# A change to a kernel

A Trainium2 kernel in raw Bass. Each change is traced through the code before it is run; then its result is given, and at the end why.

## The inputs

From the reference program:

~~~python
kernel_name = 'mk_seq_preln_d1_jaxref_r8_30298d'
_drawn_inputs = setup_inputs
def setup_inputs(seed: int=0):
    np.random.seed(seed)
    _w = jnp.asarray
    def _L0_attn_setup():
        import jax, jax.numpy as jnp
        import numpy as np
        D_MODEL = 128
        N_HEADS = 16
        D_HEAD = D_MODEL // N_HEADS
        B, L = (2, 256)
        key = jax.random.key(seed)
        ks = jax.random.split(key, 9)
        s = 1.0 / np.sqrt(D_MODEL)
        inp = {'x': jax.random.normal(ks[0], (B, L, D_MODEL), dtype=jnp.float32)}
        for i, name in enumerate(['wq', 'wk', 'wv', 'wo']):
            inp[name + '_w'] = jax.random.normal(ks[1 + 2 * i], (D_MODEL, D_MODEL), dtype=jnp.float32) * s
            inp[name + '_b'] = jax.random.normal(ks[2 + 2 * i], (D_MODEL,), dtype=jnp.float32) * 0.01
        return inp
    _L0_attn_in = _L0_attn_setup()
    def _L0_ffn_setup():
        import jax, jax.numpy as jnp
        import numpy as np
        NUM_EXPERTS = 8
        TOP_K = 2
        key = jax.random.key(seed)
        ks = jax.random.split(key, 6)
        B, S, D, H, E = (4, 128, 128, 256, NUM_EXPERTS)
        x = jax.random.normal(ks[0], (B, S, D), dtype=jnp.float32)
        Wg = jax.random.normal(ks[1], (D, E), dtype=jnp.float32) * 0.02
        W1 = jax.random.normal(ks[2], (E, D, H), dtype=jnp.float32) * 0.02
        b1 = jax.random.normal(ks[3], (E, H), dtype=jnp.float32) * 0.02
        W2 = jax.random.normal(ks[4], (E, H, D), dtype=jnp.float32) * 0.02
        b2 = jax.random.normal(ks[5], (E, D), dtype=jnp.float32) * 0.02
        return {'x': x, 'Wg': Wg, 'W1': W1, 'b1': b1, 'W2': W2, 'b2': b2}
    _L0_ffn_in = _L0_ffn_setup()
    _d = {'L0_attn_x': _L0_attn_in['x'], 'L0_attn_wq_w': _L0_attn_in['wq_w'], 'L0_attn_wq_b': _L0_attn_in['wq_b'], 'L0_attn_wk_w': _L0_attn_in['wk_w'], 'L0_attn_wk_b': _L0_attn_in['wk_b'], 'L0_attn_wv_w': _L0_attn_in['wv_w'], 'L0_attn_wv_b': _L0_attn_in['wv_b'], 'L0_attn_wo_w': _L0_attn_in['wo_w'], 'L0_attn_wo_b': _L0_attn_in['wo_b'], 'L0_ffn_Wg': _L0_ffn_in['Wg'], 'L0_ffn_W1': _L0_ffn_in['W1'], 'L0_ffn_b1': _L0_ffn_in['b1'], 'L0_ffn_W2': _L0_ffn_in['W2'], 'L0_ffn_b2': _L0_ffn_in['b2']}
    _x0 = _d['L0_attn_x']
    _d['L0_attn_x'] = jax.random.normal(jax.random.fold_in(jax.random.key(seed), 1), (8, 512, 128), dtype=_x0.dtype)
    del _x0
    return _d
def setup_inputs(seed=0):
    import zlib
    import numpy as np
    out = dict(_drawn_inputs(seed))
    spreads = {}
    factors = {'L0_attn_wq_b': 5.877,
     'L0_attn_wk_b': 8.0,
     'L0_attn_wv_b': 8.0,
     'L0_attn_wo_b': 200.0,
     'L0_ffn_Wg': 21.42,
     'L0_ffn_W1': 24.238,
     'L0_ffn_b1': 178.831,
     'L0_ffn_W2': 8.0,
     'L0_ffn_b2': 200.0}
    for name, (base, spread) in spreads.items():
        noise = np.random.default_rng([zlib.crc32(name.encode()), seed]).standard_normal(out[name].shape)
        drawn = base * np.exp(spread * noise) if base else spread * noise
        out[name] = jnp.asarray(drawn.astype(out[name].dtype))
    for name, factor in factors.items():
        out[name] = (out[name] * factor).astype(out[name].dtype)
    return out
~~~

## The kernel

This version passes the check below. Parts that the changes do not touch are left out, as marked.

~~~python
from contextlib import ExitStack
import concourse.bass as bass
from concourse import mybir
ALU = mybir.AluOpType
ACT = mybir.ActivationFunctionType
AX_X = mybir.AxisListType.X
F32 = mybir.dt.float32
BF16 = mybir.dt.bfloat16
I32 = mybir.dt.int32
U32 = mybir.dt.uint32
P = 128
HEADS = 16
DH = P // HEADS
EPS = 1e-5
def wait(eng, sem, value, most=None):
    if isinstance(value, int):
        value = value if most is None else min(value, most)
        if value <= 0:
            return
    eng.wait_ge(sem, value)
def tile_slots(stages, n_tiles):
    lags = [lag for lag, _ in stages]
    for s in range(min(lags), n_tiles + max(lags)):
        for lag, stage in stages:
            if 0 <= s - lag < n_tiles:
                stage(s - lag)
def preln_linear_attention_moe(nc, x, w_qkv, b_qkv, w_o, b_o, w_gate, w1, b1, w2, b2, out):
    B, L, D = x.shape
    E, _, H = w1.shape
    T = L // P
    N = B * T
    TOKENS = N * P
    HC = H // P
# ... lines 34 to 54 stand in the diff
    AHEAD = [range(0, T), range(T, 2 * T), range(2 * T, N)]
    assert D == P and T == 4 and H == HC * P
    with ExitStack() as ctx:
        def sb(name, shape, dt=F32):
            return ctx.enter_context(nc.sbuf_tensor(name, shape, dt))
# ... lines 60 to 66 stand in the diff
        w2_at = sb("w2_at", [1, TABLE], I32)
        ident = sb("ident", [P, P])
        causal = sb("causal", [P, P])
        earlier = sb("earlier", [P, P], BF16)
# ... lines 71 to 80 stand in the diff
        bias_high = sb("bias_high", [P, 4 * D], BF16)
        bias_rest = sb("bias_rest", [P, 4 * D])
# ... lines 83 to 95 left out
        x_sb = sb("x_sb", [P, N * D])
        eps = sb("eps", [P, 1])
        first_log = sb("first_log", [P, 1])
        log1 = sb("log1", [P, N])
        log2 = sb("log2", [P, N])
# ... lines 101 to 107 stand in the diff
        qkv = sb("qkv", [P, QKV_RING, 3 * D])
        outer = sb("outer", [P, OUTER_RING, OUTER])
# ... lines 110 to 113 left out
        stats2 = sb("stats2", [P, N, 6])
        mv2 = sb("mv2", [P, N, 2])
        norm2 = sb("norm2", [P, N, 2])
        rows = sb("rows", [P, N, K, ROW])
# ... lines 118 to 120 left out
        expd = sb("expd", [P, T, E])
        gsum = sb("gsum", [P, T])
# ... lines 123 to 130 stand in the diff
        n_full = sb("n_full", [1, E])
        end_full = sb("end_full", [1, E])
        end_early = sb("end_early", [1, E + 1])
        n_early = sb("n_early", [1, E + 1])
        first_row = sb("first_row", [1, 1])
# ... lines 136 to 147 stand in the diff
        expert_f = sb("expert_f", [1, BLOCKS])
        xt = sb("xt", [P, G, ROW])
# ... lines 150 to 152 left out
        y_sb = sb("y_sb", [P, G, D])
        ps = ctx.enter_context(nc.psum_tensor("ps", [P, 8, 512], F32))
        ps_run = [ps[:, 2:4, :], ps[:, 4:6, :]]
        ps_qkv = ps[:, 0, 0:3 * D]
        ps_lg = ps[:, 0, 3 * D:3 * D + T * E].rearrange("p (t e) -> p t e", t=T)
        ps_state = ps[:, 1, 0:D]
        ps_expert = ps[:, 1, D:D + E]
        ps_T1 = ps[:, 6, 0:P]
        ps_qT = ps[:, 6, P:2 * P]
# ... lines 162 to 170 stand in the diff
        passed, fills, ident_done, masks_done, ids_done, consts = (
            sem("passed"), sem("fills"), sem("ident_done"), sem("masks_done"), sem("ids_done"), sem("consts"))
        x_in = [sem(f"x_in{b}") for b in range(B)]
        w_qkv_in, w_o_in, w_g_in, w_ffn = sem("w_qkv_in"), sem("w_o_in"), sem("w_g_in"), sem("w_ffn")
        bias_in, bias_step, bias_done = sem("bias_in"), sem("bias_step"), sem("bias_done")
        eps_done, first_done = sem("eps_done"), sem("first_done")
        stats_raw, stats_done, log1_done, rstd_done, norm_done = sem("stats_raw"), sem("stats_done"), sem("log1_done"), sem("rstd_done"), sem("norm_done")
        xn_done, T1_done, xnT_done = sem("xn_done"), sem("T1_done"), sem("xnT_done")
        qkv_mm, qkv_done, qT_mm, qT_done = sem("qkv_mm"), sem("qkv_done"), sem("qT_mm"), sem("qT_done")
        outer_done, run_done, kv_done, state_done = sem("outer_done"), sem("run_done"), sem("kv_done"), sem("state_done")
        prod_done, o_done, oT_mm, oT_done = sem("prod_done"), sem("o_done"), sem("oT_mm"), sem("oT_done")
        att_mm, x2_done = sem("att_mm"), sem("x2_done")
        stats2_raw, stats2_done, log2_done, rstd2_done, norm2_done = (
            sem("stats2_raw"), sem("stats2_done"), sem("log2_done"), sem("rstd2_done"), sem("norm2_done"))
# ... lines 185 to 210 stand in the diff
            return ap.rearrange("p (h a) -> p h a", h=HEADS)
        def bcast(ap):
# ... lines 213 to 221 stand in the diff
        def read(engine, numbers, most):
            return nc.values_load_multi_w_load_instructions(
                numbers, engines=[engine], min_val=0, max_val=most,
                skip_runtime_bounds_check_because="the table's steps bound them")[1]
        @block.sync
        def _(sp):
            def load_x(b):
                return sp.dma_start(x_sb[:, b * T * D:(b + 1) * T * D].rearrange("p (t d) -> p t d", t=T), x_t[b])
            load_x(0).then_inc(x_in[0], 16)
            sp.dma_start(wqkv_sb[:, :], w_qkv).then_inc(w_qkv_in, 16)
            load_x(1).then_inc(x_in[1], 16)
            sp.dma_start(wo_sb[:, :], w_o).then_inc(w_o_in, 16)
            for b in range(2, B):
                load_x(b).then_inc(x_in[b], 16)
            sp.dma_start(wg_sb[:, :], w_gate).then_inc(w_g_in, 16)
            sp.dma_start(w1_sb[:, :].rearrange("d (e h) -> d e h", e=E), w1.rearrange("e d h -> d e h")).then_inc(w_ffn, 16)
            sp.dma_start(b1_col[:, :], b1).then_inc(w_ffn, 16)
            for c in range(HC):
                sp.dma_start(w2_sb[:, c, :].rearrange("p (e d) -> p e d", e=E),
                             w2[:, c * P:(c + 1) * P, :].rearrange("e p d -> p e d")).then_inc(w_ffn, 16)
            sp.wait_ge(b2_step, 1)
            for part in range(3):
# ... lines 244 to 276 stand in the diff
            pool.wait_ge(fills, 1)
            pool.affine_select(out=ident[:, :], in_=ident[:, :], compare_op=ALU.not_equal, fill=1.0,
                               base=0, pattern=[[-1, P]], channel_multiplier=1).then_inc(ident_done, 1)
            pool.wait_ge(fills, N_FILLS)
            pool.affine_select(out=causal[:, :], in_=causal[:, :], compare_op=ALU.is_ge, fill=0.0,
                               base=0, pattern=[[1, P]], channel_multiplier=-1).then_inc(masks_done, 1)
            hm = heads(headmask[:, :])
            pool.affine_select(out=hm, in_=hm, compare_op=ALU.is_ge, fill=0.0,
                               base=0, pattern=[[-DH, HEADS], [0, DH]], channel_multiplier=1).then_inc(masks_done, 1)
            pool.affine_select(out=earlier[:, :], in_=earlier[:, :], compare_op=ALU.is_ge, fill=0.0,
                               base=-1, pattern=[[1, P]], channel_multiplier=-1).then_inc(consts, 1)
            pool.wait_ge(masks_done, 2)
            pool.affine_select(out=hm, in_=hm, compare_op=ALU.is_ge, fill=0.0,
# ... lines 290 to 301 stand in the diff
                k = heads(qkv[:, g % QKV_RING, D:2 * D]).unsqueeze(2).to_broadcast([P, HEADS, DH, DH])
                v = heads(qkv[:, g % QKV_RING, 2 * D:3 * D]).unsqueeze(3).to_broadcast([P, HEADS, DH, DH])
                pool.tensor_tensor(outer[:, g % OUTER_RING, :].rearrange("p (h b a) -> p h b a", h=HEADS, b=DH), k, v,
# ... lines 305 to 315 stand in the diff
                    pool.tensor_copy(b2_high[:, :], b2_rows[:, :]).then_inc(b2_step, 1)
                if g == 9:
                    pool.wait_ge(b2_step, 3)
                    pool.tensor_tensor(b2_rest[:, :], b2_rows[:, :], b2_high[:, :], ALU.subtract).then_inc(b2_step, 1)
# ... lines 320 to 322 left out
                if g == 11:
                    pool.wait_ge(b2_step, 5)
                    pool.tensor_tensor(b2_low[:, :], b2_rest[:, :], b2_middle[:, :], ALU.subtract).then_inc(b2_step, 1)
            def dispatch(g):
                wait(pool, slot_done, batches(g - g % T + T - 1))
                wait(pool, rows_done, g + 1)
                wait(pool, chosen_done, g + 1)
                apart(pool)
# ... lines 331 to 345 stand in the diff
            act.wait_ge(bias_step, 1)
            for part in range(3):
                act.dma_start(bias_bc[32 * part:32 * part + 1, 0:3 * D], b_qkv.rearrange("(one n) -> one n", one=1)).then_inc(bias_in, 16)
                act.dma_start(bias_bc[32 * part:32 * part + 1, 3 * D:4 * D], b_o.rearrange("(one n) -> one n", one=1)).then_inc(bias_in, 16)
# ... lines 350 to 390 left out
            def rows_out(g):
                wait(act, norm2_done, g + 1)
                wait(act, x2_done, g + 1)
                act.activation(rows[:, g, :, 0:D], tile(g).unsqueeze(1).to_broadcast([P, K, D]), ACT.Identity,
# ... lines 395 to 410 left out
            tile_slots([(10, variance_log2), (12, exponentials), (10, scale2_out), (2, qkv_out), (11, xn2T_out), (1, xnT_out), (6, qT_out), (10, rows_out),
                        (0, normalize), (7, oT_out), (0, deviations_ahead)], N)
            act.wait_ge(early_done, 4)
            act.wait_ge(w_ffn, (2 + HC) * 16)
            bias_at = {}
# ... lines 416 to 421 stand in the diff
                wait(act, TX_done, n + 1)
                wait(act, h_mm, n + 1 - W)
                act.activation(xT[:, n % W, :], ps_x[n % 2], ACT.Identity).then_inc(xT_done, 1)
            def hT_out(n):
                wait(act, h_mm, n + 1)
                wait(act, y_mm, n + 1 - W)
                for c in range(HC):
# ... lines 429 to 437 stand in the diff
            dve.memset(eps[:, :], EPS).then_inc(eps_done, 1)
            dve.memset(ident[:, :], 0.0).then_inc(fills, 1)
            dve.memset(causal[:, :], 1.0).then_inc(fills, 1)
            dve.memset(headmask[:, :], 1.0).then_inc(fills, 1)
            dve.memset(earlier[:, :], 1.0).then_inc(fills, 1)
            dve.memset(region_h[:, :], 0.0).then_inc(fills, 1)
# ... lines 444 to 450 stand in the diff
            dve.memset(b2_parts[:, :], 0.0).then_inc(b2_step, 1)
            def mean1_out(b):
# ... lines 453 to 459 left out
            def scale1_out(n):
                own = AHEAD[n]
                dve.wait_ge(rstd_done, n + 1)
                dve.scalar_tensor_tensor(out=norm[:, own.start:own.stop, 1], in0=mv[:, own.start:own.stop, 0], scalar=-1.0,
                                         in1=norm[:, own.start:own.stop, 0], op0=ALU.mult, op1=ALU.mult).then_inc(norm_done, 1)
# ... lines 465 to 467 left out
            def add_residual(g):
                wait(dve, att_mm, g + 1)
                dve.tensor_tensor(tile(g), ps_att, tile(g), ALU.add).then_inc(x2_done, 1)
            def stats2_out(g):
                wait(dve, x2_done, g + 1)
# ... lines 473 to 494 left out
            def attend_sum(g):
                wait(dve, prod_done, g + 1)
                wait(dve, oT_mm, g + 1 - RING)
                dve.tensor_reduce(o_sb[:, g % RING, :], prod[:, g % 2, :].rearrange("p (f a) -> p f a", a=DH),
                                  AX_X, ALU.add).then_inc(o_done, 1)
            def over_e(ap):
                return ap[:, :].unsqueeze(2).to_broadcast([P, T, E])
            def softmax_start(g):
# ... lines 503 to 505 left out
                dve.tensor_reduce(gmax[:, :], ps_lg, AX_X, ALU.max).then_inc(gmax_done, 1)
                wait(dve, gmax_done, batches(g))
                dve.tensor_tensor(shifted[:, :, :], ps_lg, over_e(gmax), ALU.subtract).then_inc(shift_done, 1)
            def softmax_end(g):
# ... lines 510 to 515 left out
                dve.tensor_reduce(gsum[:, :], expd[:, :, :], AX_X, ALU.add).then_inc(gsum_done, 1)
                for u in range(T):
                    wait(dve, top_done, T * b + u + 1)
                    apart(dve)
                    dve.max_index(top_i[:, u, :], top[:, u, :], expd[:, u, :]).then_inc(topi_done, 1)
                wait(dve, topi_done, g + 1)
# ... lines 522 to 530 stand in the diff
                wait(dve, ids_done, 1)
# ... lines 532 to 555 stand in the diff
                    dve.tensor_reduce(slot[:, b * T * K:(b + 1) * T * K].rearrange("p (t k) -> p t k", t=T), place_of[:, :, :, :],
                                      AX_X, ALU.add).then_inc(slot_done, 1)
            def early_table(g):
                if g != N - 1:
                    return
                dve.wait_ge(consts, N_CONSTS)
# ... lines 562 to 567 left out
                dve.tensor_tensor_scan(end_full[:, :], one_row[:, :], n_full[:, :], 0.0, ALU.mult, ALU.add).then_inc(early_step, 1)
                dve.wait_ge(early_step, 3)
                dve.tensor_scalar(end_early[:, 1:E + 1], end_full[:, :], float(EARLY), None, ALU.min).then_inc(early_step, 1)
                dve.wait_ge(early_step, 4)
                dve.tensor_tensor(past[:, 0:EARLY, :], block_no[:, 0:EARLY].unsqueeze(2).to_broadcast([1, EARLY, E]),
                                  end_early[:, 1:E + 1].unsqueeze(1).to_broadcast([1, EARLY, E]), ALU.is_ge).then_inc(early_step, 1)
                dve.tensor_tensor(n_early[:, 0:E], end_early[:, 1:E + 1], end_early[:, 0:E], ALU.subtract).then_inc(early_step, 1)
                dve.wait_ge(early_step, 6)
                dve.tensor_scalar(early_jump[:, :], n_early[:, 0:E], -float(P), float(REGION), ALU.mult, ALU.add).then_inc(early_step, 1)
                dve.tensor_scalar(first_row[:, :], n_early[:, 0:1], float(P), None, ALU.mult).then_inc(early_step, 1)
                dve.tensor_reduce(expert_f[:, 0:EARLY], past[:, 0:EARLY, :], AX_X, ALU.add).then_inc(early_step, 1)
                dve.wait_ge(early_step, 9)
                dve.tensor_tensor(skipped[:, 0:EARLY, :], past[:, 0:EARLY, :],
                                  early_jump[:, :].unsqueeze(1).to_broadcast([1, EARLY, E]), ALU.mult).then_inc(early_step, 1)
                experts_out(0, EARLY, early_done)
                dve.wait_ge(early_step, 10)
                dve.tensor_reduce(row_f[:, 0:EARLY], skipped[:, 0:EARLY, :], AX_X, ALU.add).then_inc(early_step, 1)
                dve.wait_ge(early_step, 11)
                dve.tensor_tensor(row_at[:, 0:EARLY], row_f[:, 0:EARLY], block_row[:, 0:EARLY], ALU.add).then_inc(early_done, 1)
# ... lines 587 to 593 stand in the diff
                dve.tensor_tensor(end_row[:, :], ps_cnt, region_of[0:1, :], ALU.add).then_inc(end_row_done, 1)
                dve.tensor_scalar(cnt_i[:, :], ps_cnt, float(P - 1), None, ALU.add).then_inc(table_step, 1)
                dve.wait_ge(table_step, 1)
                dve.tensor_scalar(cnt_i[:, :], cnt_i[:, :], P.bit_length() - 1, None, ALU.arith_shift_right).then_inc(table_step, 1)
# ... lines 598 to 624 stand in the diff
            dve.tensor_copy(bias_high[:, :], bias_bc[:, :]).then_inc(bias_step, 1)
            dve.wait_ge(bias_step, 3)
            dve.tensor_tensor(bias_rest[:, :], bias_bc[:, :], bias_high[:, :], ALU.subtract).then_inc(bias_step, 1)
# ... lines 628 to 632 left out
            dve.tensor_tensor(bias_parts[64:65, :], bias_rest[64:65, :], bias_middle[64:65, :], ALU.subtract).then_inc(bias_done, 1)
            mean1_out(1)
            scale1_out(1)
            for b in range(2, B):
                mean1_out(b)
            dve.wait_ge(masks_done, 3)
            dve.wait_ge(consts, 4)
            dve.tensor_copy(ps_expert, expert_no[:, :]).then_inc(expert_done, 1)
            tile_slots([(6, stats2_out), (6, mean2_out), (5, add_residual), (9, softmax_end), (1, attend_sum),
                        (8, softmax_start), (0, attend), (0, scales_ahead), (9, places), (6, shift2_out),
                        (2, state_out), (EARLY_AFTER, early_table)], N)
            dve.wait_ge(early_done, 4)
            dve.wait_ge(w_ffn, (2 + HC) * 16)
            w1_from = {}
# ... lines 647 to 652 stand in the diff
            def w1_out(n):
                wait(dve, h_mm, n + 1 - W)
                dve.tensor_copy(w1_of[:, n % W, :], w1_sb[:, bass.ds(w1_from[n], H)]).then_inc(w1_done, 1)
            def y_out(n):
# ... lines 657 to 670 stand in the diff
                wait(pe, xn_done, g + 1)
# ... lines 672 to 674 left out
            def project(g):
# ... lines 676 to 680 left out
                pe.matmul(ps_qkv, ones[:, :], bias_parts[:, 0:3 * D], start=False, stop=True).then_inc(qkv_mm, 1)
            def q_transposed(g):
# ... lines 683 to 685 left out
                wait(pe, xnT_done, g + 5, N)
# ... lines 687 to 718 left out
            def project_out(g):
# ... lines 720 to 724 left out
                pe.matmul(ps_att, ones[:, :], bias_parts[:, 3 * D:4 * D], start=False, stop=True).then_inc(att_mm, 1)
            def transpose2(g):
                wait(pe, rows_done, g + 1)
                wait(pe, oT_done, g + 4, N)
                wait(pe, xn2T_done, g)
                pe.transpose(ps_T2, rows[:, g, 0, 0:D], ident[:, :]).then_inc(T2_done, 1)
            def gate(g):
                wait(pe, xn2T_done, g + 1)
                wait(pe, qkv_done, g + 10, N)
# ... lines 734 to 737 left out
            def rank(g):
# ... lines 739 to 741 left out
                if b == 0:
                    pe.wait_ge(consts, 4)
                wait(pe, picked_done, b + 1)
# ... lines 745 to 774 stand in the diff
                pe.wait_ge(xt_in[n % G], 16 * (n // G + 1))
                wait(pe, xT_done, n - 1)
                pe.transpose(ps_x[n % 2], xt[:, n % G, 0:D], ident[:, :]).then_inc(TX_done, 1)
# ... lines 778 to 785 left out
            def output(n):
                wait(pe, hT_done, HC * (n + 1))
                wait(pe, y_done, n - 1)
                for c in range(HC):
                    pe.matmul(ps_y[n % 2], hT[:, n % W, c, :], w2_sb[:, c, bass.ds(w2_from[n], D)], start=(c == 0), stop=False)
                wait(pe, b2_done, 3 * 16)
                pe.matmul(ps_y[n % 2], ones[:, :], b2_parts[:, bass.ds(w2_from[n], D)], start=False, stop=True).then_inc(y_mm, 1)
            tile_slots([(2, hidden), (0, transpose_x), (4, output), (-3, registers)], BLOCKS)
# ... lines 794 to 819 left out
~~~

## The check

Each version is built for the chip and then run in the instruction-level simulator with its race detector on. The run must end, and the outputs must be finite and agree with the reference within bounds. A version can fail by a data race, a semaphore race, a deadlock, NaN or inf, wrong values, a read of memory that it has not written, or a refusal by the build. The simulator fills memory that was never written with NaN and refuses most reads of bytes that still belong to an earlier tile.

## Change 1, to the kernel above

~~~diff
--- before.py
+++ after.py
@@ -34,21 +34,26 @@
     OUTER = D * DH
     K = 2
     ROW = D + 2
-    REGION = TOKENS + P
-    PAD_BLOCK = E * REGION
-    NOWHERE = K * TOKENS
+    KE = K * E
+    REGION = TOKENS + 2 * P
+    PAD_BLOCK = KE * REGION
+    NOWHERE = TOKENS
     G = 16
     W = 4
     READ = 16
     STATE_AFTER = 7
-    BLOCKS = (K * TOKENS + E * (P - 1)) // P
+    HALF = (TOKENS + E * (P - 1)) // P
+    BLOCKS = K * HALF
     TABLE = -(-BLOCKS // READ) * READ
-    SEEN = 3
+    SEEN = 6
     EARLY = READ
-    LATE = BLOCKS - EARLY
+    LATE = HALF - EARLY
     EARLY_AFTER = 3
     FINAL_AT = 4
-    assert EARLY <= G and EARLY * P + E * (P - 1) <= SEEN * T * P * K
+    SECOND_AT = 18
+    SECOND_FROM = 2 * READ
+    PADS_AT = 24
+    assert EARLY <= G and EARLY * P + E * (P - 1) <= SEEN * T * P and SECOND_FROM <= HALF
     RING = 4
     OUTER_RING = 3
     QKV_RING = 2 * T
@@ -60,7 +65,6 @@
         def sem(name):
             return ctx.enter_context(nc.semaphore(name))
         dispatched = nc.dram_tensor("dispatched", [PAD_BLOCK + P, ROW], F32, kind="Internal").ap()
-        returned = nc.dram_tensor("returned", [K * TOKENS, D], F32, kind="Internal").ap()
         row_at = sb("row_at", [1, TABLE], I32)
         w1_at = sb("w1_at", [1, TABLE], I32)
         b1_at = sb("b1_at", [1, TABLE], I32)
@@ -71,10 +75,11 @@
         ones = sb("ones", [P, P], BF16)
         headmask = sb("headmask", [P, P])
         expert_no = sb("expert_no", [P, E])
-        region_of = sb("region_of", [1, E])
-        region_h = sb("region_h", [P, E], BF16)
-        block_no = sb("block_no", [1, BLOCKS])
-        block_row = sb("block_row", [1, BLOCKS])
+        region_of = sb("region_of", [1, KE])
+        region_step = sb("region_step", [1, E])
+        region_h = sb("region_h", [P, KE], BF16)
+        block_no = sb("block_no", [1, HALF])
+        block_row = sb("block_row", [1, HALF])
         padding = sb("padding", [P, ROW])
         wqkv_sb = sb("wqkv_sb", [P, 3 * D])
         bias_bc = sb("bias_bc", [P, 4 * D])
@@ -101,7 +106,6 @@
         stats = sb("stats", [P, N, 6])
         mv = sb("mv", [P, N, 2])
         norm = sb("norm", [P, N, 2])
-        back = sb("back", [P, N * K * D])
         xn = sb("xn", [P, RING, D])
         xnT = sb("xnT", [P, RING, P])
         qT = sb("qT", [P, T, P])
@@ -123,8 +127,7 @@
         grec = sb("grec", [P, T])
         top = sb("top", [P, T, E])
         top_i = sb("top_i", [P, T, E], U32)
-        pick = sb("pick", [P, T, K, E])
-        picked = sb("picked", [P, B + 1, T + 1, E], BF16)
+        picked = sb("picked", [P, B + 1, T + 1, K, E], BF16)
         place_of = sb("place_of", [P, T, K, E])
         slot = sb("slot", [P, N * K], I32)
         seen_i = sb("seen_i", [1, E], I32)
@@ -136,12 +139,14 @@
         early_jump = sb("early_jump", [1, E])
         n_rest = sb("n_rest", [1, E])
         n_moved = sb("n_moved", [1, E])
-        cnt_i = sb("cnt_i", [1, E], I32)
-        end_row = sb("end_row", [1, E], I32)
-        n_blocks = sb("n_blocks", [1, E])
+        cnt_i = sb("cnt_i", [1, KE], I32)
+        end_row = sb("end_row", [1, KE], I32)
+        n_blocks = sb("n_blocks", [1, KE])
         one_row = sb("one_row", [1, E])
         end_block = sb("end_block", [1, E])
         jump = sb("jump", [1, E])
+        end_second = sb("end_second", [1, E])
+        jump_second = sb("jump_second", [1, E])
         past = sb("past", [1, BLOCKS, E])
         skipped = sb("skipped", [1, BLOCKS, E])
         row_f = sb("row_f", [1, BLOCKS])
@@ -162,9 +167,9 @@
         ps_oT = ps[:, 6, 2 * P:3 * P]
         ps_T2 = ps[:, 6, 3 * P:4 * P]
         ps_att = ps[:, 7, 0:P]
-        ps_place = ps[:, 7, P:P + T * E].rearrange("p (t e) -> p t e", t=T)
-        ps_cnt = ps[0:1, 7, P + T * E:P + T * E + E]
-        ps_seen = ps[0:1, 7, P + T * E + E:P + T * E + 2 * E]
+        ps_place = ps[:, 7, P:P + T * KE].rearrange("p (t k e) -> p t k e", t=T, k=K)
+        ps_cnt = ps[0:1, 7, P + T * KE:P + T * KE + KE]
+        ps_seen = ps[0:1, 7, P + T * KE + KE:P + T * KE + KE + E]
         ps_x = [ps[:, u, 0:P] for u in range(2)]
         ps_h = [ps[:, 2 + u, 0:H] for u in range(2)]
         ps_y = [ps[:, 4 + u, 0:D] for u in range(2)]
@@ -185,26 +190,28 @@
         rows_done, T2_done, xn2T_done, lg_mm = sem("rows_done"), sem("T2_done"), sem("xn2T_done"), sem("lg_mm")
         gmax_done, shift_done, exp_done, gsum_done = sem("gmax_done"), sem("shift_done"), sem("exp_done"), sem("gsum_done")
         expert_done, grec_done, top_done, topi_done = sem("expert_done"), sem("grec_done"), sem("top_done"), sem("topi_done")
-        chosen_done, pick_done, picked_done, before_done, place_mm = (
-            sem("chosen_done"), sem("pick_done"), sem("picked_done"), sem("before_done"), sem("place_mm"))
-        placeof_done, slot_done, dispatch_done = sem("placeof_done"), sem("slot_done"), sem("dispatch_done")
+        chosen_done, picked_done, before_done, place_mm = (
+            sem("chosen_done"), sem("picked_done"), sem("before_done"), sem("place_mm"))
+        placeof_done, slot_done = sem("placeof_done"), sem("slot_done")
+        dispatch_done = [sem(f"dispatch_done{k}") for k in range(K)]
         first_dispatch_done, seen_mm, seen_done, early_step, early_done, table_zero = (
             sem("first_dispatch_done"), sem("seen_mm"), sem("seen_done"), sem("early_step"), sem("early_done"), sem("table_zero"))
-        cnt_mm, table_step, end_row_done, table_done, pads_done = sem("cnt_mm"), sem("table_step"), sem("end_row_done"), sem("table_done"), sem("pads_done")
+        cnt_mm, table_step, end_row_done, table_done = sem("cnt_mm"), sem("table_step"), sem("end_row_done"), sem("table_done")
+        second_step, second_done = sem("second_step"), sem("second_done")
+        pads_done = [sem(f"pads_done{k}") for k in range(K)]
+        pad_block_done = sem("pad_block_done")
         xt_in = [sem(f"xt_in{t}") for t in range(G)]
         TX_done, xT_done, w1_done, h_mm, hT_done, y_mm, y_done = (
             sem("TX_done"), sem("xT_done"), sem("w1_done"), sem("h_mm"), sem("hT_done"), sem("y_mm"), sem("y_done"))
         return_done = [sem(f"return_done{t}") for t in range(G)]
-        back_in = [sem(f"back_in{b}") for b in range(B)]
-        first_added, both_added = sem("first_added"), sem("both_added")
         stored = sem("stored")
         b2_in, b2_step, b2_done = sem("b2_in"), sem("b2_step"), sem("b2_done")
         def tile(g):
             return x_sb[:, g * P:(g + 1) * P]
         def states(g):
             return (T - 1) * (g // T) + g % T if g >= 0 else 0
-        def returns(t):
-            return (BLOCKS - t - 1) // G + 1
+        def returns(t, blocks):
+            return (blocks - t - 1) // G + 1
         def batches(g):
             return (g + 1) // T if g >= 0 else 0
         def heads(ap):
@@ -213,9 +220,9 @@
             return ap.partition_broadcast(P)
         x_t = x.rearrange("b (t p) d -> b p t d", p=P)
         out_t = out.rearrange("b (t p) d -> b p t d", p=P)
-        back_t = returned.rearrange("(b t p k) d -> b p t (k d)", b=B, t=T, k=K)
+        out_rows = out.rearrange("b l d -> (b l) d")
         N_FILLS = 6
-        N_CONSTS = 8
+        N_CONSTS = 10
         block = ctx.enter_context(nc.Block())
         def apart(eng):
             eng.sem_inc(passed, 1)
@@ -244,33 +251,43 @@
                 sp.dma_start(b2_rows[32 * part:32 * part + 1, :], b2.rearrange("(one n) -> one n", one=1)).then_inc(b2_in, 16)
             sp.wait_ge(consts, N_CONSTS)
             sp.wait_ge(fills, N_FILLS)
-            sp.dma_start(dispatched[PAD_BLOCK:PAD_BLOCK + P, :], padding[:, :]).then_inc(pads_done, 16)
+            sp.dma_start(dispatched[PAD_BLOCK:PAD_BLOCK + P, :], padding[:, :]).then_inc(pad_block_done, 16)
             sp.wait_ge(b2_step, 6)
             for part, piece in enumerate((b2_high, b2_middle, b2_low)):
                 sp.dma_start(b2_parts[32 * part:32 * part + 1, :], piece[32 * part:32 * part + 1, :]).then_inc(b2_done, 16)
+            for b in range(B):
+                sp.wait_ge(x2_done, (b + 1) * T)
+                sp.dma_start(out_t[b], x_sb[:, b * T * D:(b + 1) * T * D].rearrange("p (t d) -> p t d", t=T)).then_inc(stored, 16)
             row_of = {}
+            def write_pads(k):
+                for row in read(mybir.EngineType.SP, end_row[0:1, k * E:(k + 1) * E], PAD_BLOCK):
+                    sp.dma_start(dispatched[bass.ds(row, P), :], padding[:, :]).then_inc(pads_done[k], 16)
             def load_block(n):
+                if n == PADS_AT:
+                    write_pads(1)
+                if n == SECOND_FROM:
+                    sp.wait_ge(second_done, 4)
+                if n == HALF:
+                    sp.wait_ge(pads_done[1], 16 * E)
+                    sp.wait_ge(dispatch_done[1], 16 * N)
                 if n % READ == 0:
                     row_of.update(enumerate(read(mybir.EngineType.SP, row_at[0:1, n:min(n + READ, BLOCKS)], PAD_BLOCK), n))
                 wait(sp, return_done[n % G], 16 * (n // G))
                 sp.dma_start(xt[:, n % G, :], dispatched[bass.ds(row_of[n], P), :]).then_inc(xt_in[n % G], 16)
             sp.wait_ge(early_done, 4)
-            sp.wait_ge(first_dispatch_done, 16 * SEEN * T * K)
+            sp.wait_ge(first_dispatch_done, 16 * SEEN * T)
             for n in range(EARLY):
                 load_block(n)
             sp.wait_ge(end_row_done, 1)
-            for row in read(mybir.EngineType.SP, end_row[0:1, 0:E], PAD_BLOCK):
-                sp.dma_start(dispatched[bass.ds(row, P), :], padding[:, :]).then_inc(pads_done, 16)
+            write_pads(0)
             sp.wait_ge(table_done, 4)
-            sp.wait_ge(pads_done, 16 * (E + 1))
-            sp.wait_ge(dispatch_done, 16 * (N - SEEN * T) * K)
+            sp.wait_ge(pads_done[0], 16 * E)
+            sp.wait_ge(pad_block_done, 16)
+            sp.wait_ge(dispatch_done[0], 16 * (N - SEEN * T))
             for n in range(EARLY, BLOCKS):
                 load_block(n)
             for t in range(G):
-                sp.wait_ge(return_done[t], 16 * returns(t))
-            for b in range(B):
-                sp.dma_start(back[:, b * T * K * D:(b + 1) * T * K * D].rearrange("p (t f) -> p t f", t=T),
-                             back_t[b]).then_inc(back_in[b], 16)
+                sp.wait_ge(return_done[t], 16 * returns(t, BLOCKS))
             sp.wait_ge(stored, 16 * B)
         @block.gpsimd
         def _(pool):
@@ -290,12 +307,12 @@
                                base=DH - 1, pattern=[[DH, HEADS], [0, DH]], channel_multiplier=-1).then_inc(masks_done, 1)
             pool.iota(expert_no[:, :], pattern=[[1, E]], base=0, channel_multiplier=0,
                       allow_small_or_imprecise_dtypes=True).then_inc(consts, 1)
-            pool.iota(region_of[:, :], pattern=[[REGION, E]], base=0, channel_multiplier=0,
+            pool.iota(region_of[:, :], pattern=[[REGION, KE]], base=0, channel_multiplier=0,
                       allow_small_or_imprecise_dtypes=True).then_inc(consts, 1)
-            pool.iota(region_h[0:1, :], pattern=[[REGION, E]], base=0, channel_multiplier=0,
+            pool.iota(region_h[0:1, :], pattern=[[REGION, KE]], base=0, channel_multiplier=0,
                       allow_small_or_imprecise_dtypes=True).then_inc(consts, 1)
-            pool.iota(rows[:, :, :, D:ROW].bitcast(I32), pattern=[[P * K, N], [1, K], [0, ROW - D]], base=0,
-                      channel_multiplier=K).then_inc(ids_done, 1)
+            pool.iota(rows[:, :, :, D:ROW].bitcast(I32), pattern=[[P, N], [0, K], [0, ROW - D]], base=0,
+                      channel_multiplier=1).then_inc(ids_done, 1)
             def outer_product(g):
                 wait(pool, qkv_done, g + 1)
                 wait(pool, run_done, g + 1 - OUTER_RING)
@@ -305,11 +322,13 @@
                                    ALU.mult).then_inc(outer_done, 1)
                 if g == 0:
                     pool.iota(padding[:, D:ROW].bitcast(I32), pattern=[[0, ROW - D]], base=NOWHERE, channel_multiplier=0).then_inc(consts, 1)
-                    pool.iota(block_no[:, :], pattern=[[1, BLOCKS]], base=0, channel_multiplier=0,
+                    pool.iota(block_no[:, :], pattern=[[1, HALF]], base=0, channel_multiplier=0,
                               allow_small_or_imprecise_dtypes=True).then_inc(consts, 1)
-                    pool.iota(block_row[:, :], pattern=[[P, BLOCKS]], base=0, channel_multiplier=0,
+                    pool.iota(block_row[:, :], pattern=[[P, HALF]], base=0, channel_multiplier=0,
                               allow_small_or_imprecise_dtypes=True).then_inc(consts, 1)
                     pool.memset(one_row[:, :], 1.0).then_inc(consts, 1)
+                    pool.memset(region_step[:, 0:E - 1], float(REGION)).then_inc(consts, 1)
+                    pool.memset(region_step[:, E - 1:E], float((E + 1) * REGION)).then_inc(consts, 1)
             def split_bias(g):
                 if g == 8:
                     pool.wait_ge(b2_in, 3 * 16)
@@ -331,15 +350,20 @@
                 for k in range(K):
                     pool.indirect_dma_start(
                         out=dispatched[:, :], out_offset=bass.IndirectOffsetOnAxis(ap=slot[:, g * K + k:g * K + k + 1], axis=0),
-                        in_=rows[:, g, k, :], in_offset=None).then_inc(first_dispatch_done if g < SEEN * T else dispatch_done, 16)
+                        in_=rows[:, g, k, :], in_offset=None).then_inc(first_dispatch_done if k == 0 and g < SEEN * T else dispatch_done[k], 16)
             tile_slots([(16, dispatch), (0, outer_product), (0, split_bias)], N)
             def send_back(n):
+                if n == 0:
+                    pool.wait_ge(stored, 16 * B)
+                if n == HALF:
+                    for t in range(G):
+                        pool.wait_ge(return_done[t], 16 * returns(t, HALF))
                 wait(pool, y_done, n + 1)
                 apart(pool)
                 pool.indirect_dma_start(
-                    out=returned[:, :], out_offset=bass.IndirectOffsetOnAxis(ap=xt[:, n % G, D:D + 1].bitcast(I32), axis=0),
+                    out=out_rows, out_offset=bass.IndirectOffsetOnAxis(ap=xt[:, n % G, D:D + 1].bitcast(I32), axis=0),
                     in_=y_sb[:, n % G, :], in_offset=None,
-                    bounds_check=K * TOKENS - 1, oob_is_err=False).then_inc(return_done[n % G], 16)
+                    bounds_check=TOKENS - 1, oob_is_err=False, compute_op=ALU.add).then_inc(return_done[n % G], 16)
             tile_slots([(0, send_back)], BLOCKS)
         @block.scalar
         def _(act):
@@ -416,6 +440,8 @@
             def bias_registers(n):
                 if n == EARLY:
                     act.wait_ge(table_done, 4)
+                if n == SECOND_FROM:
+                    act.wait_ge(second_done, 4)
                 if n % READ == 0:
                     bias_at.update(enumerate(read(mybir.EngineType.Activation, b1_at[0:1, n:min(n + READ, BLOCKS)], (E - 1) * HC), n))
             def xT_out(n):
@@ -429,9 +455,6 @@
                     act.activation(hT[:, n % W, c, :], ps_h[n % 2][:, c * P:(c + 1) * P], ACT.Relu,
                                    bias=b1_col[:, bass.ds(bias_at[n] + c, 1)]).then_inc(hT_done, 1)
             tile_slots([(1, xT_out), (3, hT_out), (-3, bias_registers)], BLOCKS)
-            for b in range(B):
-                act.wait_ge(both_added, b + 1)
-                act.dma_start(out_t[b], x_sb[:, b * T * D:(b + 1) * T * D].rearrange("p (t d) -> p t d", t=T)).then_inc(stored, 16)
         @block.vector
         def _(dve):
             dve.memset(bias_bc[:, :], 0.0).then_inc(bias_step, 1)
@@ -444,7 +467,7 @@
             dve.memset(padding[:, :], 0.0).then_inc(fills, 1)
             dve.memset(ones[:, :], 1.0).then_inc(bias_done, 1)
             dve.memset(bias_parts[:, :], 0.0).then_inc(bias_step, 1)
-            dve.memset(picked[:, 0, T, :], 0.0).then_inc(before_done, 1)
+            dve.memset(picked[:, 0, T, :, :], 0.0).then_inc(before_done, 1)
             dve.memset(end_early[:, :], 0.0).then_inc(table_zero, 1)
             dve.memset(n_early[:, :], 0.0).then_inc(table_zero, 1)
             dve.memset(b2_rows[:, :], 0.0).then_inc(b2_step, 1)
@@ -522,9 +545,10 @@
                 wait(dve, expert_done, 1)
                 if g + STATE_AFTER < N:
                     wait(dve, kv_done, states(g + STATE_AFTER))
-                dve.tensor_tensor(pick[:, :, :, :], top_i[:, :, 0:K].unsqueeze(3).to_broadcast([P, T, K, E]),
-                                  ps_expert.unsqueeze(1).unsqueeze(1).to_broadcast([P, T, K, E]),
-                                  ALU.is_equal).then_inc(pick_done, 1)
+                with nc.allow_low_precision("zero or one is exact in bfloat16"):
+                    dve.tensor_tensor(picked[:, b, 0:T, :, :], top_i[:, :, 0:K].unsqueeze(3).to_broadcast([P, T, K, E]),
+                                      ps_expert.unsqueeze(1).unsqueeze(1).to_broadcast([P, T, K, E]),
+                                      ALU.is_equal).then_inc(picked_done, 1)
                 wait(dve, gsum_done, b + 1)
                 dve.reciprocal(grec[:, :], gsum[:, :]).then_inc(grec_done, 1)
                 wait(dve, grec_done, b + 1)
@@ -532,24 +556,20 @@
                 for u in range(T):
                     dve.tensor_scalar(rows[:, g + 1 - T + u, :, D + 1], top[:, u, 0:K], grec[:, u:u + 1], None,
                                       ALU.mult).then_inc(chosen_done, 1)
-                wait(dve, pick_done, b + 1)
-                with nc.allow_low_precision("zero or one is exact in bfloat16"):
-                    dve.tensor_reduce(picked[:, b, 0:T, :], pick[:, :, :, :].rearrange("p t k e -> p t e k"),
-                                      AX_X, ALU.add).then_inc(picked_done, 1)
                 wait(dve, picked_done, b + 1)
                 wait(dve, before_done, b + 1)
-                with nc.allow_low_precision("whole numbers up to 64 are exact in bfloat16"):
-                    dve.tensor_reduce(picked[:, b + 1, T, :], picked[:, b, :, :].rearrange("p t e -> p e t"),
+                with nc.allow_low_precision("whole numbers up to 32 are exact in bfloat16"):
+                    dve.tensor_reduce(picked[:, b + 1, T, :, :], picked[:, b, :, :, :].rearrange("p t k e -> p k e t"),
                                       AX_X, ALU.add).then_inc(before_done, 1)
             def places(g):
                 if g % T < T - 1:
                     return
                 b = g // T
                 wait(dve, place_mm, b + 1)
-                if b == SEEN:
+                if b == SEEN - 1:
                     dve.wait_ge(seen_mm, 1)
                     dve.tensor_copy(seen_i[:, :], ps_seen).then_inc(seen_done, 1)
-                dve.tensor_tensor(place_of[:, :, :, :], pick[:, :, :, :], ps_place.unsqueeze(2).to_broadcast([P, T, K, E]),
+                dve.tensor_tensor(place_of[:, :, :, :], picked[:, b, 0:T, :, :], ps_place,
                                   ALU.mult).then_inc(placeof_done, 1)
                 wait(dve, placeof_done, b + 1)
                 with nc.allow_low_precision("a single term of each sum is not zero"):
@@ -587,7 +607,7 @@
             def experts_out(first, last, done):
                 for at, each in ((w1_at, H), (b1_at, HC), (w2_at, D)):
                     dve.tensor_scalar(at[:, first:last], expert_f[:, first:last], float(E - 1), float(each), ALU.min, ALU.mult).then_inc(done, 1)
-            def final_table(n):
+            def first_table(n):
                 if n != FINAL_AT:
                     return
                 dve.wait_ge(cnt_mm, 1)
@@ -598,27 +618,50 @@
                 dve.wait_ge(table_step, 2)
                 dve.tensor_copy(n_blocks[:, :], cnt_i[:, :]).then_inc(table_step, 1)
                 dve.wait_ge(table_step, 3)
-                dve.tensor_tensor(n_rest[:, :], n_blocks[:, :], n_early[:, 0:E], ALU.subtract).then_inc(table_step, 1)
-                dve.tensor_tensor(n_moved[:, :], n_blocks[:, :], n_early[:, 1:E + 1], ALU.subtract).then_inc(table_step, 1)
+                dve.tensor_tensor(n_rest[:, :], n_blocks[:, 0:E], n_early[:, 0:E], ALU.subtract).then_inc(table_step, 1)
+                dve.tensor_tensor(n_moved[:, :], n_blocks[:, 0:E], n_early[:, 1:E + 1], ALU.subtract).then_inc(table_step, 1)
                 dve.wait_ge(table_step, 5)
                 dve.tensor_tensor_scan(end_block[:, :], one_row[:, :], n_rest[:, :], 0.0, ALU.mult, ALU.add).then_inc(table_step, 1)
-                dve.tensor_scalar(jump[:, :], n_moved[:, :], -float(P), float(REGION), ALU.mult, ALU.add).then_inc(table_step, 1)
+                dve.scalar_tensor_tensor(out=jump[:, :], in0=n_moved[:, :], scalar=-float(P), in1=region_step[:, :],
+                                         op0=ALU.mult, op1=ALU.add).then_inc(table_step, 1)
                 dve.wait_ge(table_step, 7)
-                dve.tensor_tensor(past[:, EARLY:BLOCKS, :], block_no[:, 0:LATE].unsqueeze(2).to_broadcast([1, LATE, E]),
+                dve.tensor_tensor(past[:, EARLY:HALF, :], block_no[:, 0:LATE].unsqueeze(2).to_broadcast([1, LATE, E]),
                                   end_block[:, :].unsqueeze(1).to_broadcast([1, LATE, E]), ALU.is_ge).then_inc(table_step, 1)
                 dve.wait_ge(table_step, 8)
-                dve.tensor_reduce(expert_f[:, EARLY:BLOCKS], past[:, EARLY:BLOCKS, :], AX_X, ALU.add).then_inc(table_step, 1)
+                dve.tensor_reduce(expert_f[:, EARLY:HALF], past[:, EARLY:HALF, :], AX_X, ALU.add).then_inc(table_step, 1)
                 dve.wait_ge(table_step, 9)
-                dve.tensor_tensor(skipped[:, EARLY:BLOCKS, :], past[:, EARLY:BLOCKS, :],
+                dve.tensor_tensor(skipped[:, EARLY:HALF, :], past[:, EARLY:HALF, :],
                                   jump[:, :].unsqueeze(1).to_broadcast([1, LATE, E]), ALU.mult).then_inc(table_step, 1)
-                experts_out(EARLY, BLOCKS, table_done)
+                experts_out(EARLY, HALF, table_done)
                 dve.wait_ge(table_step, 10)
-                dve.tensor_reduce(row_f[:, EARLY:BLOCKS], skipped[:, EARLY:BLOCKS, :], AX_X, ALU.add).then_inc(table_step, 1)
+                dve.tensor_reduce(row_f[:, EARLY:HALF], skipped[:, EARLY:HALF, :], AX_X, ALU.add).then_inc(table_step, 1)
                 dve.wait_ge(table_step, 11)
-                dve.tensor_tensor(row_f[:, EARLY:BLOCKS], row_f[:, EARLY:BLOCKS], block_row[:, 0:LATE], ALU.add).then_inc(table_step, 1)
+                dve.tensor_tensor(row_f[:, EARLY:HALF], row_f[:, EARLY:HALF], block_row[:, 0:LATE], ALU.add).then_inc(table_step, 1)
                 dve.wait_ge(table_step, 12)
-                dve.tensor_scalar(row_at[:, EARLY:BLOCKS], row_f[:, EARLY:BLOCKS], first_row[:, 0:1], float(PAD_BLOCK),
+                dve.tensor_scalar(row_at[:, EARLY:HALF], row_f[:, EARLY:HALF], first_row[:, 0:1], float(PAD_BLOCK),
                                   ALU.add, ALU.min).then_inc(table_done, 1)
+            def second_table(n):
+                if n != SECOND_AT:
+                    return
+                dve.wait_ge(table_step, 3)
+                dve.tensor_tensor_scan(end_second[:, :], one_row[:, :], n_blocks[:, E:KE], 0.0, ALU.mult, ALU.add).then_inc(second_step, 1)
+                dve.tensor_scalar(jump_second[:, :], n_blocks[:, E:KE], -float(P), float(REGION), ALU.mult, ALU.add).then_inc(second_step, 1)
+                dve.wait_ge(second_step, 2)
+                dve.tensor_tensor(past[:, HALF:BLOCKS, :], block_no[:, :].unsqueeze(2).to_broadcast([1, HALF, E]),
+                                  end_second[:, :].unsqueeze(1).to_broadcast([1, HALF, E]), ALU.is_ge).then_inc(second_step, 1)
+                dve.wait_ge(second_step, 3)
+                dve.tensor_reduce(expert_f[:, HALF:BLOCKS], past[:, HALF:BLOCKS, :], AX_X, ALU.add).then_inc(second_step, 1)
+                dve.wait_ge(second_step, 4)
+                dve.tensor_tensor(skipped[:, HALF:BLOCKS, :], past[:, HALF:BLOCKS, :],
+                                  jump_second[:, :].unsqueeze(1).to_broadcast([1, HALF, E]), ALU.mult).then_inc(second_step, 1)
+                experts_out(HALF, BLOCKS, second_done)
+                dve.wait_ge(second_step, 5)
+                dve.tensor_reduce(row_f[:, HALF:BLOCKS], skipped[:, HALF:BLOCKS, :], AX_X, ALU.add).then_inc(second_step, 1)
+                dve.wait_ge(second_step, 6)
+                dve.tensor_tensor(row_f[:, HALF:BLOCKS], row_f[:, HALF:BLOCKS], block_row[:, :], ALU.add).then_inc(second_step, 1)
+                dve.wait_ge(second_step, 7)
+                dve.tensor_scalar(row_at[:, HALF:BLOCKS], row_f[:, HALF:BLOCKS], float(E * REGION), float(PAD_BLOCK),
+                                  ALU.add, ALU.min).then_inc(second_done, 1)
             mean1_out(0)
             scale1_out(0)
             dve.wait_ge(bias_in, 6 * 16)
@@ -647,6 +690,8 @@
             def registers(n):
                 if n == EARLY:
                     dve.wait_ge(table_done, 4)
+                if n == SECOND_FROM:
+                    dve.wait_ge(second_done, 4)
                 if n % READ == 0:
                     last = min(n + READ, BLOCKS)
                     w1_from.update(enumerate(read(mybir.EngineType.DVE, w1_at[0:1, n:last], (E - 1) * H), n))
@@ -657,14 +702,7 @@
                 wait(dve, y_mm, n + 1)
                 wait(dve, return_done[n % G], 16 * (n // G))
                 dve.tensor_scalar(y_sb[:, n % G, :], ps_y[n % 2], xt[:, n % G, D + 1:D + 2], None, ALU.mult).then_inc(y_done, 1)
-            tile_slots([(5, y_out), (0, w1_out), (0, final_table), (-3, registers)], BLOCKS)
-            for b in range(B):
-                x2_b = x_sb[:, b * T * D:(b + 1) * T * D].rearrange("p (t d) -> p t d", t=T)
-                y_b = back[:, b * T * K * D:(b + 1) * T * K * D].rearrange("p (t k d) -> p t k d", t=T, k=K)
-                dve.wait_ge(back_in[b], 16)
-                dve.tensor_tensor(x2_b, x2_b, y_b[:, :, 0, :], ALU.add).then_inc(first_added, 1)
-                dve.wait_ge(first_added, b + 1)
-                dve.tensor_tensor(x2_b, x2_b, y_b[:, :, 1, :], ALU.add).then_inc(both_added, 1)
+            tile_slots([(5, y_out), (0, w1_out), (0, first_table), (0, second_table), (-3, registers)], BLOCKS)
         @block.tensor
         def _(pe):
             def transpose1(g):
@@ -745,30 +783,32 @@
                 wait(pe, before_done, b + 1)
                 wait(pe, x2_done, g + 5, N)
                 wait(pe, placeof_done, b)
-                pe.matmul(ps_place, earlier[:, :], picked[:, b, 0:T, :], start=True, stop=False, skip_group_check=True)
+                pe.matmul(ps_place, earlier[:, :], picked[:, b, 0:T, :, :], start=True, stop=False, skip_group_check=True)
                 for u in range(T - 1):
-                    pe.matmul(ps_place[:, u + 1:T, :], ones[:, :],
-                              picked[:, b, u, :].unsqueeze(1).to_broadcast([P, T - 1 - u, E]),
+                    pe.matmul(ps_place[:, u + 1:T, :, :], ones[:, :],
+                              picked[:, b, u, :, :].unsqueeze(1).to_broadcast([P, T - 1 - u, K, E]),
                               start=False, stop=False, skip_group_check=True)
-                pe.matmul(ps_place, ones[:, :], picked[:, b, T, :].unsqueeze(1).to_broadcast([P, T, E]),
+                pe.matmul(ps_place, ones[:, :], picked[:, b, T, :, :].unsqueeze(1).to_broadcast([P, T, K, E]),
                           start=False, stop=False, skip_group_check=True)
-                pe.matmul(ps_place, ones[:, :], region_h[:, :].unsqueeze(1).to_broadcast([P, T, E]),
+                pe.matmul(ps_place, ones[:, :], region_h[:, :].unsqueeze(1).to_broadcast([P, T, KE]),
                           start=False, stop=True, skip_group_check=True).then_inc(place_mm, 1)
-                if b == SEEN:
-                    pe.matmul(ps_seen, ones[:, 0:1], picked[:, SEEN, T, :], start=True, stop=True).then_inc(seen_mm, 1)
+                if b == SEEN - 1:
+                    pe.matmul(ps_seen, ones[:, 0:1], picked[:, SEEN, T, 0, :], start=True, stop=True).then_inc(seen_mm, 1)
             pe.wait_ge(ident_done, 1)
             pe.wait_ge(w_qkv_in, 16)
             tile_slots([(3, running_sums), (11, gate), (5, q_transposed), (7, o_transposed), (5, sum_state), (1, project),
                         (0, transpose1), (10, transpose2), (7, project_out), (12, rank)], N)
             pe.wait_ge(before_done, B + 1)
             pe.wait_ge(placeof_done, B)
-            pe.matmul(ps_cnt, ones[:, 0:1], picked[:, B, T, :], start=True, stop=True).then_inc(cnt_mm, 1)
+            pe.matmul(ps_cnt, ones[:, 0:1], picked[:, B, T, :, :], start=True, stop=True).then_inc(cnt_mm, 1)
             pe.wait_ge(early_done, 4)
             pe.wait_ge(w_ffn, (2 + HC) * 16)
             w2_from = {}
             def registers(n):
                 if n == EARLY:
                     pe.wait_ge(table_done, 4)
+                if n == SECOND_FROM:
+                    pe.wait_ge(second_done, 4)
                 if n % READ == 0:
                     w2_from.update(enumerate(read(mybir.EngineType.PE, w2_at[0:1, n:min(n + READ, BLOCKS)], (E - 1) * D), n))
             def transpose_x(n):
~~~

### Trace

1. Hunks in order.
- Constants: KE=16, REGION=4096+256=4352, PAD_BLOCK=69632, NOWHERE=4096, HALF=5112//128=39, BLOCKS=78, TABLE=80, SEEN=6, LATE=23, plus SECOND_AT, SECOND_FROM=32 and PADS_AT.
- `returned` and `back` go. `region_of`, `region_h`, `cnt_i`, `end_row` and `n_blocks` widen to 16. `region_step`, `end_second` and `jump_second` arrive. `block_no` and `block_row` shrink to 39.
- `pick` goes; `picked` becomes [P, 9, 5, 2, 8] bf16.
- Bank 7: `ps_place` is 64 wide, `ps_cnt` 16, `ps_seen` 8.
- Semaphores: `pick_done`, `back_in`, `first_added` and `both_added` go. `dispatch_done` and `pads_done` split per k. `second_step`, `second_done` and `pad_block_done` are new.
- SP stores x2 to `out` early, writes pads per k and loads blocks in two halves.
- Pool: new iotas, two memsets, per-k dispatch counts, and an accumulating scatter into `out`.
- Act and DVE: closing loops removed, `second_done` waits added.
- DVE: `picked` made directly; `places` takes the seen counts at `b == SEEN - 1`; `first_table` and `second_table`.
- PE: `rank` uses the k axis and counts seen at `b == SEEN - 1`; `ps_cnt` covers both k.

2. Region encoding. Does bf16 `region_h` hold 15·4352=65280? 4352 is 17·256, and 17·15=255 needs 8 significant bits, so every multiple is exact. Bank 7 ends at column 128+64+16+8=216, inside 512.

3. `consts`. The passing total is 8; `region_step` adds two memsets, giving 10 = `N_CONSTS`. The two memsets write disjoint columns 0:7 and 7:8, which together cover `[1, E]`.

4. Dispatch counts. k=0, g<24 gives 24 DMAs on `first_dispatch_done`, and SP waits `16 * SEEN * T` = 384 = 16·24. The remainder is 8 DMAs on `dispatch_done[0]`, awaited as 16·8. k=1 gives 32, awaited as `16 * N`. All three agree.

5. Early blocks. Six batches hold 3072 first choices. Partial blocks waste at most 1016, leaving 2056 ≥ 2048, so 16 full blocks exist provided the seen counts really cover six batches.

6. First table. Past all experts the jumps sum to 7·REGION + 9·REGION = PAD_BLOCK less 128·(blocks moved), and `block_row` with `first_row` restores the rest. The result is at or above PAD_BLOCK and is clamped by the min. For expert e the sum gives e·REGION+128·j. In the second table, E·REGION plus eight jumps also reaches PAD_BLOCK. Block totals never pass 39 per half.

7. Accumulation into `out`. Each accumulating DMA reads its destination and writes later, with nothing holding the bytes; the Trainium skill (DMA: Bandwidth & Descriptors) requires a semaphore wait between overlapping ones. The base store is awaited by `pool.wait_ge(stored, 16 * B)` at n=0. Within one half a token appears once. At n=39 Pool waits every `return_done[t]` to 16·`returns(t, HALF)`: t=0 gives 38//16+1=3 and t=7 gives 31//16+1=2. Those match blocks 0,16,32 and 7,23. Pads carry row 4096, beyond bound 4095, and are dropped. Issuing from Pool is legal for an accumulate. Semaphores close this one.

8. Does the early `out` store deadlock SP? It needs `x2_done` up to 32, from `add_residual`, whose printed waits involve nothing later on SP. `b2_done` is issued before the stores. `second_done` at n=32 comes from DVE slot 18, whose own `registers` call for n=32 falls at slot 29. SP can load past block 18 without it. No cycle is visible.

9. `picked` and its marker. The memset of `picked[:, 0, T, :, :]` raises `before_done` to 1. Batch b's reduction writes `picked[:, b + 1, T, :, :]` and raises it to b+2. So `picked[:, 1, T]` is ready at 2, `picked[:, 5, T]` at 6, `picked[:, 6, T]` at 7. The final read of `picked[:, B, T]` agrees: `pe.wait_ge(before_done, B + 1)`, with B=8 needing 9.

10. `rank` trips. b=0 reads `picked[:, 0, T]` after `before_done` ≥ 1: correct. At b=3 the old code read `picked[:, 3, T, :]` after `before_done` ≥ 4: correct, since that row was ready at 4. At b=5 the new code waits `before_done` ≥ 6 and then issues
`pe.matmul(ps_seen, ones[:, 0:1], picked[:, SEEN, T, 0, :], ...)`, a read of `picked[:, 6, T, 0, :]`, which needs 7. That is one short.

11. Does another wait close the gap? `picked_done` ≥ 6 is raised by the `is_equal` instruction inside `softmax_end(23)`. DVE then does the reciprocal, four `chosen_done` products and only afterwards the reduction into `picked[:, 6, T]`. `x2_done` ≥ 28 comes from `add_residual(27)`, lag 5, DVE slot 32. `softmax_end(23)`, lag 9, is also slot 32 but follows it in the list. `placeof_done` ≥ 5 is `places(19)`, slot 28. None of these lies after the reduction.

12. Could earlier PE work have ordered it? PE calls up to slot 35 include `gate(24)`, `project_out(28)`, `transpose2(25)`, `o_transposed(28)` and `sum_state(30)`. `attend_sum(28)` is DVE slot 29 and `softmax_start(23)` is slot 31, both before `softmax_end(23)`. Some PE lines (739 to 741, 734 to 737, sums and state) are left out. The waits printed around `rank` contain no 7 on `before_done`, and the known dependencies stop before the reduction. The `ps_place` matmuls in front of the read order nothing against DVE: engines run independently except through semaphores, as the Trainium skill's architecture page says.

13. Consequence. DVE writes `picked[:, 6, T, :, :]` while PE may read `picked[:, 6, T, 0, :]`, with no happens-before edge from write to read. The later `places` wait on `seen_mm` orders DVE's copy of `ps_seen` and what DVE issues after it, not the earlier reduction. If PE wins, the bytes are also unwritten and `seen_i` is rubbish; if DVE wins, the counts are right but the pair stays unordered.

14. Remaining places. `places` now reads `picked[:, b, 0:T]`, never overwritten by a later batch, and `place_mm` b+1 follows `picked_done`. It has one PSUM tensor input, which is legal. `second_table` reads `n_blocks[:, E:KE]` after `table_step` 3, and its `past` columns 39:78 do not touch the first table's. `pads_done[0]` and `pads_done[1]` each get 8 DMAs, matching 16·E. Pad rows start at the end of each expert's count, after all dispatched rows.

15. Weighing. Addresses, counts and the two-half accumulation hold. The fault is the seen-count matmul, moved from b=SEEN to b=SEEN-1 with its `before_done` wait still at b+1. A race detector should report the unordered read and write on `picked` in any schedule; NaN or an unwritten read would need PE to arrive first. Forecast: a data race. The residual doubt is an omitted line that orders PE behind that reduction.

Verdict before the run: it fails with a data race (chance of passing: 10 in 100).

### Result

The version read memory that it had not written, or went out of bounds.

~~~text
RuntimeError: Attempt to read data for sbuf tensor picked (id: 67) accessed memory that's uninitialized
~~~

## Trying a fix

Step 10 found this fault: the uninitialized bytes of `picked` are row `picked[:, 6, T, 0, :]`, read at `before_done` 6 but ready only at 7. The repair must make the `ps_seen` matmul wait for 7; placing the wait directly before it leaves the `ps_place` matmuls free.

~~~diff
--- before.py
+++ after.py
@@ -794,4 +794,5 @@
                           start=False, stop=True, skip_group_check=True).then_inc(place_mm, 1)
                 if b == SEEN - 1:
+                    pe.wait_ge(before_done, SEEN + 1)
                     pe.matmul(ps_seen, ones[:, 0:1], picked[:, SEEN, T, 0, :], start=True, stop=True).then_inc(seen_mm, 1)
             pe.wait_ge(ident_done, 1)
~~~

The reduction into `picked[:, 6, T, :, :]` raises `before_done` to 7, so the wait orders the read after the write. No deadlock appears: after raising `picked_done` to 6, `softmax_end(23)` waits for nothing that PE has yet to issue, and `places(23)`, which waits on `seen_mm`, comes later. The main doubt is a fault hidden until now in the table, pad or accumulate code, which the trace found sound. Chance of passing: 82 in 100.

The patched version passed the check.

The run confirms that one wait for 7 on `before_done`, directly before the `ps_seen` matmul, cures the fault; the patched version was not run on a chip. The `ps_place` matmuls and `place_mm` keep their earlier start. PE's later work now stands behind the sixth batch's reduction. The same wait ahead of the `ps_place` matmuls would also order the read, but would hold those back too. Hunks of the change were not tested one by one.

## Why change 1 failed

The deciding rule, from the architecture page of the Trainium skill, is that engines are ordered only by semaphores. So the read needs a wait that is met only after the write of its bytes, on the count that this write raises or on one raised after it. In the original kernel the read stood at `b == SEEN` with `SEEN` = 3, where the wait for `b + 1` = 4 was exactly the count for row 3. A chip would be exposed too (not run): stale bytes could give a wrong `seen_i` and a wrong early table.

The trace in hindsight. Step 15 went wrong: "A race detector should report the unordered read and write on `picked` in any schedule". It assumed that the detector would speak first. It said rightly that an unwritten read needs PE to arrive first, but did not weigh which engine does.

Step 11 already held the evidence: after `picked_done`, DVE still has the reciprocal, four `chosen_done` products and then the reduction. Against that stand one plus three plus one plus one `ps_place` matmuls on PE. The row also has no earlier writer, so an early read meets bytes never written, and the stated check refuses such a read. The printed code does not fix which side comes first, so a read of unwritten memory stood open as a result beside a race report. The "any schedule" claim is therefore false.

Counts that recheck: 384 for `first_dispatch_done`, 10 for `N_CONSTS`, 2056 against 2048, and bank 7 ending at column 216.

To carry over. When the loop trip or the index of a read changes, recompute the semaphore value that marks that index written, and check that some wait ahead of the read is ordered after that write. If the bytes have no earlier writer and the reader can arrive first, the check may report an unwritten read instead of a race.
